# A change to a kernel

A Trainium2 kernel in raw Bass. Each change is traced through the code before it is run; then its result is given, and at the end why.

## The inputs

From the reference program:

~~~python
kernel_name = 'mk_conv_attn_hybrid_d2_conv_nhwc512_r2_d53e91'
~~~

The reference program's inputs, by name, type and shape:

~~~text
x: float32 [4, 32, 32, 256]
L0_conv_W_theta: float32 [256, 32]
L0_conv_b_theta: float32 [32]
L0_conv_W_phi: float32 [256, 32]
L0_conv_b_phi: float32 [32]
L0_conv_W_g: float32 [256, 32]
L0_conv_b_g: float32 [32]
L0_conv_W_out: float32 [32, 256]
L0_conv_b_out: float32 [256]
L1_attn_w_qkv: float32 [768, 256]
L1_attn_w_out: float32 [256, 256]
L1_attn_b_out: float32 [256]
L1_ffn_W_gate: float32 [256, 16]
L1_ffn_W1: float32 [16, 256, 512]
L1_ffn_W2: float32 [16, 512, 256]
~~~

## The kernel

This version passes the check below. Parts that the changes do not touch are left out, as marked.

~~~python
from contextlib import ExitStack
import concourse.bass as bass
from concourse import mybir
P = 128
ALU = mybir.AluOpType
ACT = mybir.ActivationFunctionType
AX = mybir.AxisListType
F32 = mybir.dt.float32
BF16 = mybir.dt.bfloat16
I32 = mybir.dt.int32
U32 = mybir.dt.uint32
HEADS = 8
PINV_ITERS = 6
EPS_LN = 1e-5
QUADS = 4
class Chain:
    def __init__(self, sem, per_pass=0):
        self.sem, self.per_pass, self.n = sem, per_pass, 0
    def link(self, eng, ins, i=None):
        self.n += 1
        ins.then_inc(self.sem, 1)
        eng.wait_ge(self.sem, self.n if i is None else i * self.per_pass + self.n)
    def close(self):
        assert self.n == self.per_pass, ("steps of a pass", self.n)
        self.n = 0
def conv_attn_nystrom_moe_kernel(
    nc, x, w_theta, b_theta, w_phi, b_phi, w_g, b_g, w_out0, b_out0, w_qkv, w_out1, b_out1, w_gate, w1, w2, out,
):
    B, HH, WW, D = x.shape
    N = HH * WW
    T = B * N
    NT = N // P
    TT = T // P
    KC = D // P
    F = w_theta.shape[1]
    HD = D // HEADS
    M = P
    RUN = N // M
    GH = P // HD
    NG = HEADS // GH
    E, _, H = w1.shape
    HC = H // P
    BLOCKS = 2 * T // P + E
    NO_ROW = 4 * T
    HALF = N // 2
# ... lines 46 to 49 left out
    rows_dram = nc.dram_tensor("rows_scratch", (T, D + 2), F32, kind="Internal").ap()
    with ExitStack() as ctx:
        def sb(name, shape, dt=F32):
            return ctx.enter_context(nc.sbuf_tensor(name, shape, dt))
        def sem(name):
            return ctx.enter_context(nc.semaphore(name))
        PS = ctx.enter_context(nc.psum_tensor("PS", [P, 8, 512], F32))
        ident = sb("ident", [P, P])
        stacked_ident = sb("stacked_ident", [P, HD])
        ones = sb("ones", [P, P])
# ... lines 60 to 65 left out
        wo0_sb = low[:, 2560:2816]
        bias_col = sb("bias_col", [P, 1])
        bo0 = low[:, 2816:3072]
        bo1 = low[:, 3072:3328]
        wgate_sb = sb("wgate_sb", [P, KC, E])
        t2 = sb("t2", [P, NT, D])
        logits = sb("logits", [P, TT, E])
        arena = sb("arena", [P, 32 * 1024])
        xs = arena[:, 0:2048].rearrange("p (t d) -> p t d", d=D)
        xb = arena[:, 2048:4096].rearrange("p (t d) -> p t d", d=D)
        x1 = arena[:, 4096:6144].rearrange("p (t d) -> p t d", d=D)
        xn = arena[:, 6144:8192].rearrange("p (t d) -> p t d", d=D)
        xT = arena[:, 8192:10240].rearrange("p (c n) -> p c n", c=KC)
        thT = arena[:, 10240:11264]
        phT = arena[:, 11264:12288]
        gT = arena[:, 12288:13312]
        Pm = arena[:, 13312:15360].rearrange("p (b n) -> p b n", b=2)
        PT = arena[:, 15360:17408].rearrange("p (b n) -> p b n", b=2)
        qT = arena[:, 17408:19456].rearrange("p (c n) -> p c n", c=KC)
        kT = arena[:, 19456:21504].rearrange("p (c n) -> p c n", c=KC)
        x0T = arena[:, 30720:32768].rearrange("p (c n) -> p c n", c=KC)
        gateT = arena[:, 25600:26624]
        v = arena[:, 21504:23552].rearrange("p (t d) -> p t d", d=D)
        RX = arena[:, 23552:25600].rearrange("p (g h r m) -> p g h r m", g=NG, h=GH, r=2)
        AT = arena[:, 26624:27648].rearrange("p (g n) -> p g n", g=NG)
        kl_bd = arena[:, 27648:28672].rearrange("p (g n) -> p g n", g=NG)
        ql_bd = arena[:, 28672:29696].rearrange("p (g n) -> p g n", g=NG)
        misc = low[:, 3328:4352].rearrange("p (a n) -> p a n", a=4)
        g_sb = misc[:, 0, :].rearrange("p (t f) -> p t f", f=F)
# ... lines 95 to 98 left out
        OT = low[:, 4864:5376].rearrange("p (b n) -> p b n", b=2)
        inv_T = arena[:, 30208:30720].rearrange("p (b d) -> p b d", b=2)
        head_sum = sb("head_sum", [P, 2, HEADS])
        head_inv = sb("head_inv", [P, 2, HEADS])
# ... lines 103 to 109 left out
        BW = BLOCKS + 4
        iota_i = sb("iota_i", [P, 256], I32)
        iota_e = sb("iota_e", [P, E])
        iota_blk = sb("iota_blk", [P, BW])
# ... lines 114 to 125 left out
        pos = sb("pos", [P, TT * 2])
        pos_i = sb("pos_i", [P, 3, TT * 2], I32)
        pos_lo = sb("pos_lo", [P, TT * 2], BF16)
        pos_hi = sb("pos_hi", [P, TT * 2], BF16)
        col_e = sb("col_e", [P, 6, E])
        col_ei = sb("col_ei", [P, E], I32)
        total = low[:, 0:512]
        run = low[:, 512:1024]
# ... lines 134 to 138 left out
        ST = 4
# ... lines 140 to 142 left out
        slot = sb("slot", [P, 4, BW])
        slot_i = sb("slot_i", [P, BW], I32)
        pick_i = sb("pick_i", [P, BW], I32)
        token_of = sb("token_of", [P, BW], I32)
        row_of = sb("row_of", [P, BW], I32)
        expert_of = sb("expert_of", [P, BW], I32)
        w1_sb = arena[:, 0:E * KC * H]
        w2_sb = arena[:, E * KC * H:E * (KC * H + HC * D)]
        gather_ix = sb("gather_ix", [P, 4], I32)
        scatter_ix = sb("scatter_ix", [P, 4], I32)
        xg = low[:, 0:4 * (D + 2)].rearrange("p (b d) -> p b d", b=4)
        xgT = low[:, 1040:1552].rearrange("p (b c n) -> p b c n", b=2, c=KC)
# ... lines 155 to 160 left out
        consts_ready = sem("consts_ready")
        tpg_loaded = sem("tpg_loaded")
        weights_loaded = sem("weights_loaded")
        raw_w_loaded = sem("raw_w_loaded")
        prep_mm = sem("prep_mm")
        prep_copied = sem("prep_copied")
        padded = sem("padded")
        pool_chain = Chain(sem("pool_chain"))
        dve_chain0 = Chain(sem("dve_chain0"))
        dve_steps = Chain(sem("dve_steps"), 45)
        dve_chain2 = Chain(sem("dve_chain2"))
        x_loaded = sem("x_loaded")
        xb_ready = sem("xb_ready")
        x1b_ready = sem("x1b_ready")
        x1_done = sem("x1_done")
        bulk_mm = sem("bulk_mm")
        bulk_dve = sem("bulk_dve")
        bulk_act = sem("bulk_act")
        tpg_mm = sem("tpg_mm")
        tpg_ready = sem("tpg_ready")
        gt_mm = sem("gt_mm")
        g_ready = sem("g_ready")
        s_mm = sem("s_mm")
        s_max = sem("s_max")
        s_exp = sem("s_exp")
        t_mm = sem("t_mm")
        t_dve = sem("t_dve")
        t_act = sem("t_act")
        pv_mm = sem("pv_mm")
        ot_ready = sem("ot_ready")
# ... lines 191 to 237 left out
        y_copied = sem("y_copied")
        gate_chain = Chain(sem("gate_chain"), 8)
        gates_made = sem("gates_made")
        gates_stored = sem("gates_stored")
        out_stored = sem("out_stored")
        block = ctx.enter_context(nc.Block())
        pieces = [(p, g, None) for p in ("scores", "transpose", "norm 1", "norm inf", "start") for g in range(NG)]
        pieces += [(k, g, pair) for k in range(PINV_ITERS - 1) for g in range(NG) for pair in range(2)]
        pieces += [(PINV_ITERS - 1, g, None) for g in range(NG)]
        n_pieces = len(pieces)
        assert n_pieces == 4 * NT
        slot_pieces = {h: pieces[NG + 4 * h:NG + 4 * h + 4] for h in range(NT)}
        PIECE_BANK = {n + 1: (7, 1)[n] if n < NG else (1, 6)[n % 2] for n in range(n_pieces)}
        piece_no = {pg: n + 1 for n, pg in enumerate(pieces)}
        BULK = 24
        FIRST = 4
        UNIT_BANK = dict(enumerate([6, 7, 4, 5, 2, 3, 6, 7, 0, 1, 4, 5, 2, 3, 0, 1, 4, 5, 6, 7, 4, 5, 4, 5]))
        UNIT_BANK.update({-4: 4, -3: 5, -2: 6, -1: 7})
        UNIT_PREV = {6: 0, 7: 1, 10: 2, 11: 3, 12: 4, 13: 5, 14: 8, 15: 9, 20: 16, 21: 17, 22: 20, 23: 21}
        mm_count = lambda i, n: i * BULK + (FIRST + n + 1)
        dve_count = lambda i, n: i * (BULK // 2) + (FIRST // 2 + n // 2 + 1)
        act_count = lambda i, n: i * (BULK // 2) + (FIRST // 2 + (n + 1) // 2)
        UNITS = 3 * NT
        RAW = 13312
        def s_banks(u):
            return 4 if NT <= u < 2 * NT else (4, 6)[u % 2]
        passed = {e: sem(f"passed_{e}") for e in ("pool", "pe", "dve", "sp")}
        def apart(eng, name):
            eng.sem_inc(passed[name], 1)
        @block.gpsimd
        def _(pool):
            link = lambda ins: pool_chain.link(pool, ins)
            link(pool.memset(ident[:], 0.0))
            link(pool.affine_select(out=ident[:], in_=ident[:], compare_op=ALU.not_equal, fill=1.0, base=0,
                                    pattern=[[-1, P]], channel_multiplier=1))
            link(pool.memset(stacked_ident[:], 0.0))
            for j in range(QUADS):
                link(pool.affine_select(out=stacked_ident[:], in_=stacked_ident[:], compare_op=ALU.not_equal,
                                        fill=1.0, base=-HD * j, pattern=[[-1, HD]], channel_multiplier=1))
# ... lines 277 to 283 left out
            pool.wait_ge(weights_loaded, 16 * 7)
            pool.sem_inc(xn_free, 1)
            pool_steps = Chain(sem("pool_steps"), 2 * NT)
            def deviation(t, i):
                pool_steps.link(pool, pool.tensor_scalar(aggr[:, t, 2:3], aggr[:, t, 1:2], EPS_LN, None, ALU.add), i)
                return pool.tensor_tensor(aggr[:, t, 3:4], aggr[:, t, 2:3], minus_half[:], ALU.pow)
            def add_bias(j):
                pool.wait_ge(x_loaded, (j + 1) * 16)
                pool.tensor_tensor(xb, xs, bo0.unsqueeze(1).broadcast_to([P, NT, D]), ALU.add).then_inc(xb_ready, 1)
            add_bias(0)
            with pool.Fori(0, B) as i:
                for t in range(NT + 1):
                    if t < NT:
                        pool.wait_ge(x1_done, i * NT + t + 1)
                        apart(pool, "pool")
                        deviation(t, i).then_inc(dev_ready, 1)
                    if t >= 1:
                        pool.wait_ge(xn_ready, i * NT + t)
                        pool.tensor_tensor(x1[:, t - 1, :], x1[:, t - 1, :], bo1, ALU.add).then_inc(x1b_ready, 1)
                add_bias(i + 1)
                for t in range(NT):
                    pool.wait_ge(x2_done, i * NT + t + 1)
                    apart(pool, "pool")
                    deviation(t, i).then_inc(dev2_ready, 1)
                pool_steps.close()
                pool.wait_ge(xn2_ready, (i + 1) * NT)
                of_sample = lambda rows: rows.rearrange("(b t p) d -> b p t d", p=P, t=NT)[i]
                pool.dma_start(of_sample(rows_dram)[:, :, 0:D], xn).then_inc(xn2_stored, 16)
                pool.dma_start(of_sample(out_rows), t2[:]).then_inc(out_stored, 16)
                pool.wait_ge(xn2_stored, (i + 1) * 16)
                pool.wait_ge(out_stored, (i + 1) * 16)
                pool.sem_inc(xn_free, 1)
            def gather(n, b):
                pool.tensor_copy(gather_ix[:, b:b + 1], token_of[:, bass.ds(n, 1)]).then_inc(gix, 1)
                pool.wait_ge(gix, n + 1)
                apart(pool, "pool")
                pool.indirect_dma_start(xg[:, b, :], None, rows_dram,
                                        bass.IndirectOffsetOnAxis(ap=gather_ix[:, b:b + 1], axis=0)).then_inc(xg_loaded[b], 16)
            def add_rows(i, u, again):
# ... lines 323 to 329 left out
                elif again:
                    pool.wait_ge(y_stored[3], i * 16)
                apart(pool, "pool")
                pool.indirect_dma_start(out_rows, bass.IndirectOffsetOnAxis(ap=scatter_ix[:, u:u + 1], axis=0),
                                        y_sb[:, u, :], None, bounds_check=T - 1, oob_is_err=False,
                                        compute_op=ALU.add).then_inc(y_stored[u], 16)
            def scale_tiles(s, b, again):
                pool.wait_ge(hi_ready, s + 1)
                if again:
                    pool.wait_ge(sel_used, s - 1)
                apart(pool, "pool")
                tiles = tile_no[:].rearrange("p t k -> p (t k)")[:, bass.ds(s * (2 * ST), 2 * ST)]
                pool.tensor_tensor(hot_val[:, b, 1], hot_hi[:, b], tiles.unsqueeze(2).broadcast_to([P, 2 * ST, BLOCKS]),
                                   ALU.mult).then_inc(tiles_scaled, 1)
# ... lines 344 to 361 left out
        def _(sp):
            load_x = lambda j: sp.dma_start(xs, x_dram.rearrange("p (b t) d -> b p t d", t=NT)[j]).then_inc(x_loaded, 16)
            load_x(0)
            c = lambda ap: ap.rearrange("(f o) -> f o", o=1)
            for k, (w, b) in enumerate(((w_theta, b_theta), (w_phi, b_phi), (w_g, b_g))):
                sp.dma_start(w_tpg[:, :, F * k:F * k + F], w.rearrange("(c p) f -> p c f", p=P)).then_inc(tpg_loaded, 16)
                sp.dma_start(bias_col[F * k:F * k + F, :], c(b)).then_inc(tpg_loaded, 16)
            sp.dma_start(arena[:, RAW:RAW + 6 * D].rearrange("p (r d) -> p r d", d=D),
                         w_qkv.rearrange("(r p) d -> p r d", p=P)).then_inc(raw_w_loaded, 16)
            sp.dma_start(arena[:, RAW + 6 * D:RAW + 8 * D].rearrange("p (r d) -> p r d", d=D),
                         w_out1.rearrange("(r p) d -> p r d", p=P)).then_inc(raw_w_loaded, 16)
            for dst, src in (
                *[(wo0_sb[F * j:F * j + F, :], w_out0) for j in range(QUADS)],
                (bo0, b_out0.partition_broadcast(P)), (bo1, b_out1.partition_broadcast(P)),
                (wgate_sb[:], w_gate.rearrange("(c p) e -> p c e", p=P)),
            ):
                sp.dma_start(dst, src).then_inc(weights_loaded, 16)
            with sp.Fori(0, B - 1) as i:
                sp.wait_ge(x_loaded, (i + 1) * 16)
                sp.wait_ge(bulk_mm, i * BULK + FIRST)
                sp.wait_ge(xb_ready, i + 1)
                apart(sp, "sp")
                load_x(i + 1)
            sp.wait_ge(x_loaded, B * 16)
            sp.sem_inc(x_loaded, 16)
            sp.wait_ge(sample_done, B)
            sp.wait_ge(xn2_stored, 16 * B)
            sp.wait_ge(gates_made, 1)
            sp.dma_start(rows_dram.rearrange("(t p) d -> p t d", p=P)[:, :, D:D + 2], gates[:]).then_inc(gates_stored, 16)
            for e in range(E):
                sp.dma_start(w1_sb.rearrange("p (e c h) -> p e c h", e=E, c=KC)[:, e],
                             w1.rearrange("e (c p) h -> p e c h", p=P)[:, e]).then_inc(experts_loaded, 16)
                sp.dma_start(w2_sb.rearrange("p (e c d) -> p e c d", e=E, c=HC)[:, e],
                             w2.rearrange("e (c p) d -> p e c d", p=P)[:, e]).then_inc(experts_loaded, 16)
                sp.wait_ge(experts_loaded, 32 * (e + 1))
            for u in range(4):
                sp.wait_ge(y_stored[u], 16 * (BLOCKS // 4))
        def transposes(pe, dst_bank, srcs):
            for n, s in enumerate(srcs):
                mm = pe.transpose(PS[0:s.shape[1], dst_bank, n * P:n * P + s.shape[0]], s, ident[0:s.shape[0], 0:s.shape[0]])
            return mm
        @block.tensor
        def _(pe):
            pe.wait_ge(consts_ready, 1)
            i = 0
            def bulk_free(n):
                if n in UNIT_PREV:
                    last = UNIT_PREV[n]
                    pe.wait_ge(bulk_act if last % 2 else bulk_dve, (act_count if last % 2 else dve_count)(i, last))
            def bulk_done(n):
                pe.wait_ge(bulk_dve, dve_count(i, n))
                pe.wait_ge(bulk_act, act_count(i, n))
            def turn(n, src, half):
                for c in range(KC):
                    bulk_free(n + c)
                    srcs = [src[:, 4 * half + t, c * P:(c + 1) * P] for t in range(4)]
                    transposes(pe, UNIT_BANK[n + c], srcs).then_inc(bulk_mm, 1)
            def project(bank, w, m, half, src):
                for c in range(KC):
                    mm = pe.matmul(PS[0:m, bank, :], w[c], src[:, c, half * 512:half * 512 + 512],
                                   start=c == 0, stop=c == KC - 1)
                return mm
            def project_tpg(half):
                project(6 + half, [w_tpg[:, c, :] for c in range(KC)], 3 * F, half, x0T).then_inc(tpg_mm, 1)
            def turn_g(j):
                pe.wait_ge(tpg_ready, j * 2 + 2)
                apart(pe, "pe")
                for t in range(NT):
                    mm = pe.transpose(PS[:, 0, t * F:(t + 1) * F], gT[0:F, t * P:(t + 1) * P], ident[0:F, 0:F])
                mm.then_inc(gt_mm, 1)
            def scores(u, k):
                b = s_banks(u)
                if k == 0 and u == 2 * NT + 1:
                    pe.wait_ge(pinv_ev, (i + 1) * n_pieces)
                elif k == 0 and NT < u <= 2 * NT:
                    pe.wait_ge(s_exp, i * UNITS + u)
                elif k == 0 and u >= 2:
                    pe.wait_ge(s_exp, i * UNITS + u - 1)
                if u < NT:
                    ops = thT[:, u * P:(u + 1) * P], phT[:, k * 512:(k + 1) * 512]
                elif u < 2 * NT:
                    h = u - NT
                    ops = (ql_bd[:, h // GH, (h % GH) * M:(h % GH + 1) * M],
                           kT[:, h // GH, k * 512:(k + 1) * 512])
                else:
                    t = u - 2 * NT
                    ops = qT[:, k, t * P:(t + 1) * P], kl_bd[:, k, :]
                mm = pe.matmul(PS[:, b + k, :], ops[0], ops[1], start=True, stop=True)
                if k == 1:
                    mm.then_inc(s_mm, 1)
# ... lines 452 to 455 left out
            pe.wait_ge(tpg_loaded, 16 * 6)
            for half in range(2):
                project_tpg(half)
            pe.wait_ge(raw_w_loaded, 32)
            raw = arena[:, RAW:RAW + 8 * D].rearrange("p (r d) -> p r d", d=D)
            for n in range(4):
                srcs = [raw[:, r, c * P:(c + 1) * P] for r in (2 * n, 2 * n + 1) for c in range(KC)]
                transposes(pe, n, srcs).then_inc(prep_mm, 1)
            pe.wait_ge(prep_copied, 4)
            turn_g(0)
            pe.wait_ge(padded, 1)
            for k in range(2):
                scores(0, k)
            pe.wait_ge(weights_loaded, 16 * 7)
            with pe.Fori(0, B) as i:
                def copied(u):
                    pe.wait_ge(t_act, i * UNITS + u + 1)
                    if u >= 2 * NT:
                        pe.wait_ge(t_dve, i * NT + u - 2 * NT + 1)
                def turn_probs(u, k):
                    if k == 0:
                        pe.wait_ge(s_exp, i * UNITS + u + 1)
                        if u >= 1:
                            copied(u - 1)
                    mm = transposes(pe, 2 + k, [Pm[:, u % 2, (4 * k + n) * P:(4 * k + n + 1) * P] for n in range(4)])
                    if k == 1:
                        mm.then_inc(t_mm, 1)
                def turn_inverses(t):
                    pe.wait_ge(inv_ready, i * NT + t + 1)
                    if t == 0:
                        pe.wait_ge(pr_used, i * UNITS + 2 * NT)
                    if t >= 2:
                        pe.wait_ge(ot_ready, i * UNITS + 2 * NT + t - 1)
                    for g in range(NG):
                        for j in range(QUADS):
                            h = g * GH + j
                            mm = pe.matmul(PS[HD * j:HD * j + HD, 0, g * P:(g + 1) * P], head_inv[:, t % 2, h:h + 1].broadcast_to([P, HD]),
                                           ident[:], start=True, stop=True, tile_position=(0, HD * j))
                    mm.then_inc(inv_mm, 1)
                def values(u):
# ... lines 496 to 500 left out
                    if u >= 2 * NT:
                        pe.wait_ge(inv_copied, i * NT + min(u - 2 * NT + 2, NT))
                    pt = lambda n: PT[:, u % 2, n * P:(n + 1) * P]
                    if u < 2 * NT:
                        for r in range(2):
# ... lines 506 to 516 left out
                def finish(u):
# ... lines 518 to 528 left out
                    mm.then_inc(pr_mm, 1)
                def qk(n, r, half):
                    bulk_free(n)
                    project(UNIT_BANK[n], [wT_qkv[:, c, r * P:(r + 1) * P] for c in range(KC)], P, half, xT).then_inc(bulk_mm, 1)
                for k in range(2):
                    scores(1, k)
# ... lines 535 to 568 left out
                def value_rows(n):
                    bulk_free(n)
                    for t2 in range(2):
                        t = 2 * (n - 12) + t2
                        for c in range(KC):
                            mm = pe.matmul(PS[:, UNIT_BANK[n], t2 * D:(t2 + 1) * D], xT[:, c, t * P:(t + 1) * P],
                                           wT_qkv[:, c, 2 * D:3 * D], start=c == 0, stop=c == KC - 1)
                    mm.then_inc(bulk_mm, 1)
# ... lines 577 to 629 left out
                def head_values(hs):
                    pe.wait_ge(pr_used, i * UNITS + NT + hs[-1] + 1)
                    for h in hs:
                        mm = pe.matmul(PS[:, 1, h * HD:(h + 1) * HD], RX[:, h // GH, h % GH, 1, :], W_sb[:, h, :],
                                       start=True, stop=True)
                    return mm
                for k in range(2):
                    scores(2 * NT + 1, k)
                finish(2 * NT - 1)
                head_values(range(HEADS - 2))
                for s in range(NT + 2):
# ... lines 641 to 665 left out
                    if s == NT + 1:
                        project_tpg(1)
                def gate(half):
                    for c in range(KC):
                        mm = pe.matmul(PS[0:E, 2 + half, :], wgate_sb[:, c, :], xT[:, c, half * 512:half * 512 + 512],
                                       start=c == 0, stop=c == KC - 1)
                    mm.then_inc(gate_mm, 1)
                gate(0)
                pe.wait_ge(xn2_ready, (i + 1) * NT)
                turn(22, xn, 1)
                turn_g(i + 1)
                bulk_done(23)
                gate(1)
                for k in range(2):
                    scores(0, k)
                pe.wait_ge(gate_ready, i * 2 + 2)
                apart(pe, "pe")
                for t in range(NT):
                    mm = pe.transpose(PS[:, 1, t * E:(t + 1) * E], gateT[0:E, t * P:(t + 1) * P], ident[0:E, 0:E])
                mm.then_inc(gate_mm, 1)
            pe.wait_ge(hot_ready, 1)
            pe.matmul(PS[:, 0, :], lower_h[:], both, start=True, stop=True)
            pe.matmul(PS[:, 1, :], ones_h[:], both, start=True, stop=True).then_inc(rank_mm, 1)
            def place(s, b, first=False):
                pe.wait_ge(sel_ready, s + 1)
                pe.wait_ge(rows_scaled, s + 1)
                pe.wait_ge(tiles_scaled, s + 1)
                for j in range(2 * ST):
                    mm = pe.matmul(PS[:, 2, 0:2 * BLOCKS], hot_lo[:, b, j, :], hot_val[:, b, :, j, :],
                                   start=first and j == 0, stop=False, skip_group_check=True)
                mm.then_inc(sel_used, 1)
# ... lines 697 to 702 left out
            def turn_rows(b, r, p, m):
                pe.wait_ge(xg_loaded[b], 16 * (r + 1))
                transposes(pe, p, [xg[:, b, c * P:(c + 1) * P] for c in range(KC)]).then_inc(xt_mm, 1)
            def hidden(n, p, e):
                pe.wait_ge(xgT_ready, n + 1)
                pe.wait_ge(experts_loaded, e * 32 + 32)
                for c in range(KC):
                    mm = pe.matmul(PS[:, 2 + p, :], xgT[:, p, c, :], w1_sb[:, bass.ds(e * (KC * H) + c * H, H)],
                                   start=c == 0, stop=c == KC - 1)
                mm.then_inc(h_mm, 1)
            expert = lambda n: pe.value_load(expert_of[0:1, bass.ds(n, 1)], min_val=0, max_val=E - 1)
            pe.transpose(PS[:, 4, 0:P], ident[:], ident[:]).then_inc(ht_mm, 1)
            turn_rows(0, 0, 0, 0)
            turn_rows(1, 0, 1, 1)
# ... lines 717 to 734 left out
        def _(act):
            act.wait_ge(padded, 1)
            act.wait_ge(tpg_loaded, 16 * 6)
            i = 0
            def bulk(n, dst, scale=1.0):
                act.wait_ge(bulk_mm, mm_count(i, n))
                act.activation(dst, PS[:, UNIT_BANK[n], :], ACT.Identity, scale=scale).then_inc(bulk_act, 1)
            def tpg_out(j, half):
                act.wait_ge(tpg_mm, j * 2 + half + 1)
                for k, dst in enumerate((thT, phT, gT)):
                    rows = slice(F * k, F * k + F)
                    ins = act.activation(dst[0:F, half * 512:half * 512 + 512], PS[rows, 6 + half, :], ACT.Identity, bias=bias_col[rows, :])
                ins.then_inc(tpg_ready, 1)
            bulk(-3, x0T[:, 1, 0:512])
            bulk(-1, x0T[:, 1, 512:1024])
            for half in range(2):
                tpg_out(0, half)
            with act.Fori(0, B) as i:
                def exponentials(u):
                    act.wait_ge(s_max, i * UNITS + u + 1)
                    if u >= 2:
                        act.wait_ge(t_mm, i * UNITS + u - 1)
                    src = PS[:, s_banks(u):s_banks(u) + 2, :].rearrange("p b n -> p (b n)")
                    if u < 2 * NT:
                        if u == NT:
                            act.wait_ge(pr_used, i * UNITS + NT)
                        act.activation(Pm[:, u % 2, :], src, ACT.Exp, bias=neg_max[:, u % 2, 0:1],
                                       accum_out=row_sum[:, u % NT:u % NT + 1]).then_inc(s_exp, 1)
                    else:
                        for h in range(HEADS):
                            o = h * M
                            ins = act.activation(Pm[:, u % 2, o:o + M], src[:, o:o + M], ACT.Exp, bias=neg_max[:, u % 2, h:h + 1],
                                                 accum_out=head_sum[:, u % 2, h:h + 1])
                        ins.then_inc(s_exp, 1)
                def turned(u):
                    act.wait_ge(t_mm, i * UNITS + u + 1)
                    if u >= 2:
                        act.wait_ge(pv_mm, i * UNITS + u - 1)
                    if u < 2 * NT:
                        act.copy(PT[:, u % 2, :], PS[:, 2:4, :].rearrange("p b n -> p (b n)")).then_inc(t_act, 1)
                    else:
                        act.copy(PT[:, u % 2, 0:512], PS[:, 2, :]).then_inc(t_act, 1)
                exponentials(0)
                for s in range(NT):
# ... lines 779 to 797 left out
                    if s + 1 < NT:
                        exponentials(2 * NT + s + 1)
                    turned(2 * NT + s)
                    if s == NT - 1:
                        bulk(17, x0T[:, 1, 0:512])
                bulk(19, xT[:, 1, 0:512])
                bulk(21, x0T[:, 1, 512:1024])
                for half in range(2):
                    tpg_out(i + 1, half)
                act.wait_ge(gate_mm, 3 * i + 1)
                act.activation(gateT[0:E, 0:512], PS[0:E, 2, :], ACT.Identity).then_inc(gate_ready, 1)
                bulk(23, xT[:, 1, 512:1024])
            act.wait_ge(probs_in, 1)
            act.activation(probs, probs, ACT.Exp)
            act.activation(gates[:], gates[:], ACT.Exp).then_inc(probs_exp, 1)
            def scale_rows(s, b, again):
                act.wait_ge(hi_ready, s + 1)
                if again:
                    act.wait_ge(sel_used, s - 1)
                for k in range(2):
                    ins = act.activation(hot_val[:, b, 0, k::2, :], hot_hi[:, b, k::2, :], ACT.Copy, scale=row_no[:, k:k + 1])
                ins.then_inc(rows_scaled, 1)
            for b in range(2):
                scale_rows(b, b, False)
# ... lines 822 to 825 left out
            act.activation(hb[:, 0, :], PS[:, 2, :], ACT.Gelu).then_inc(gelu_done, 1)
            with act.Fori(0, BLOCKS // 4) as i:
                for u in range(4):
                    n = i * 4 + u
                    act.wait_ge(h_mm, n + 2)
                    act.wait_ge(ht_mm, n + 1)
                    act.activation(hb[:, 1 - u % 2, :], PS[:, 3 - u % 2, :], ACT.Gelu).then_inc(gelu_done, 1)
        @block.vector
        def _(dve):
            dve.memset(arena[:, 10240:12288], 0.0)
            dve_chain0.link(dve, dve.memset(arena[:, 27648:29696], 0.0))
            dve.memset(small[:, 0:1], 0.0).then_inc(padded, 1)
            i = 0
            def bulk(n, dst, scale=None):
                dve.wait_ge(bulk_mm, mm_count(i, n))
                src = PS[:, UNIT_BANK[n], :]
                if scale is not None:
                    cp = dve.tensor_scalar(dst, src, scale, None, ALU.mult)
                else:
                    cp = dve.tensor_copy(dst, src)
                cp.then_inc(bulk_dve, 1)
            def maxima(u, pass_no=None):
                dve.wait_ge(s_mm, (i if pass_no is None else pass_no) * UNITS + u + 1)
                if u >= 2:
                    dve.wait_ge(s_exp, i * UNITS + u - 1)
                src = PS[:, s_banks(u):s_banks(u) + 2, :].rearrange("p b n -> p (b n)")
                dst = neg_max[:, u % 2, 0:1]
                if u >= 2 * NT:
                    src, dst = src.rearrange("p (h m) -> p h m", m=M), neg_max[:, u % 2, :]
                dve.tensor_reduce(dst, src, AX.X, ALU.max, negate=True).then_inc(s_max, 1)
            def g_out(j):
                dve.wait_ge(gt_mm, j + 1)
                dve.tensor_copy(misc[:, 0, :], PS[:, 0, 0:NT * F]).then_inc(g_ready, 1)
            bulk(-4, x0T[:, 0, 0:512])
            bulk(-2, x0T[:, 0, 512:1024])
            for n in range(4):
                dve.wait_ge(prep_mm, n + 1)
                for r in (2 * n, 2 * n + 1):
                    src = PS[:, n, (r % 2) * D:(r % 2 + 1) * D].rearrange("p (c m) -> p c m", c=KC)
                    dst = wT_qkv[:, :, r * P:(r + 1) * P] if r < 6 else wT_out1[:, :, (r - 6) * P:(r - 5) * P]
                    cp = dve.tensor_copy(dst, src)
                cp.then_inc(prep_copied, 1)
            g_out(0)
            maxima(0)
            dve.wait_ge(consts_ready, 2)
            dve.tensor_copy(iota_e[:], iota_i[:, 0:E])
            dve.tensor_scalar(iota_blk[:], iota_i[:, 0:BW], float(P), None, ALU.mult)
            dve.tensor_copy(iota_lo[:], iota_i[:, 0:P])
            dve.tensor_copy(iota_hi[:], iota_i[:, 0:BLOCKS])
            dve.tensor_copy(tile_no[:], iota_i[:, 0:TT].unsqueeze(2).broadcast_to([P, TT, 2]))
            for k in range(2):
                dve.tensor_scalar(row_no[:, k:k + 1], iota_i[:, 255:256], 2.0, float(k + 1), ALU.mult, ALU.add)
            dve.memset(zero_col[:], 0.0)
            dve.tensor_copy(lower_h[:], lower[:])
            dve_chain0.link(dve, dve.tensor_copy(ones_h[:], ones[:]))
            with dve.Fori(0, B) as i:
                link = lambda ins: dve_steps.link(dve, ins, i)
                def inverses(t):
                    u = 2 * NT + t
                    dve.wait_ge(s_exp, i * UNITS + u + 1)
                    if t >= 2:
                        dve.wait_ge(inv_mm, i * NT + t - 1)
                    dve.reciprocal(head_inv[:, t % 2, :], head_sum[:, u % 2, :]).then_inc(inv_ready, 1)
                def turned(t):
                    u = 2 * NT + t
                    dve.wait_ge(t_mm, i * UNITS + u + 1)
                    dve.wait_ge(pv_mm, i * UNITS + u - 1)
                    dve.tensor_copy(PT[:, u % 2, 512:1024], PS[:, 3, :]).then_inc(t_dve, 1)
                def out_t(u):
                    dve.wait_ge(pv_mm, i * UNITS + u + 1)
                    if u >= 2:
                        dve.wait_ge(pr_mm, i * UNITS + u - 1)
                    if u < 2 * NT:
                        dve.tensor_copy(OT[:, u % 2, 0:P], PS[:, 0, 0:P]).then_inc(ot_ready, 1)
                    else:
                        dve.wait_ge(inv_copied, i * NT + u - 2 * NT + 1)
                        dve.tensor_tensor(OT[:, u % 2, :], PS[:, 0, 256:512], inv_T[:, u % 2, :], ALU.mult).then_inc(ot_ready, 1)
                def moments(row, t, done):
                    link(dve.bn_stats(stats[:, 0:6], row))
                    apart(dve, "dve")
                    dve.bn_aggr(aggr[:, t, 0:2], stats[:, 0:6]).then_inc(done, 1)
                def norm(row, t):
                    return dve.tensor_scalar(xn[:, t, :], row, aggr[:, t, 0:1], aggr[:, t, 3:4], ALU.subtract, ALU.mult)
                def t2_row(t):
                    return t2[:, t, :]
                def norm0(t):
                    dve.wait_ge(dev_ready, i * NT + t + 1)
                    norm(x1[:, t, :], t).then_inc(xn_ready, 1)
                def norm1(t):
                    dve.wait_ge(dev2_ready, i * NT + t + 1)
                    norm(t2_row(t), t).then_inc(xn2_ready, 1)
                def rows0(t):
                    u = t
                    link(dve.reciprocal(row_inv[:, t:t + 1], row_sum[:, t:t + 1]))
                    dve.wait_ge(pr_mm, i * UNITS + u + 1)
                    dve.scalar_tensor_tensor(x1[:, t, :], PS[:, 1, 0:D], row_inv[:, t:t + 1], xb[:, t, :],
                                             ALU.mult, ALU.add).then_inc(pr_used, 1)
                    dve.wait_ge(pr_used, i * UNITS + u + 1)
                    moments(x1[:, t, :], t, x1_done)
                def rows1(t):
                    u = 2 * NT + t
                    dve.wait_ge(pr_mm, i * UNITS + u + 1)
                    dve.wait_ge(x1b_ready, i * NT + t + 1)
                    dve.tensor_tensor(t2_row(t), PS[:, 1, 0:D], x1[:, t, :], ALU.add).then_inc(pr_used, 1)
                    dve.wait_ge(pr_used, i * UNITS + u + 1)
                    apart(dve, "dve")
                    moments(t2_row(t), t, x2_done)
# ... lines 933 to 954 left out
                for c in range(KC):
                    ins = dve.tensor_reduce(xm[:, c, :], xT[:, c, :].rearrange("p (m r) -> p m r", r=RUN), AX.X, ALU.add)
                ins.then_inc(xm_ready, 1)
                bulk(8, qT[:, 0, 512:1024], scale=HD ** -0.5)
                bulk(10, kT[:, 0, 512:1024])
                dve.wait_ge(lm_mm, i + 1)
                for j in range(GH):
# ... lines 962 to 964 left out
                    dve.tensor_scalar(kl_bd[rows, :, j * M:(j + 1) * M], sums[:, 1], 1.0 / RUN, None, ALU.mult)
                dve.tensor_scalar(q_lm.rearrange("p g m -> p (g m)"), PS[:, 6, 0:NG * M], HD ** -0.5 / RUN, None, ALU.mult).then_inc(lm_ready, 1)
                scale_c = small[:, 8:16]
                heads = lambda ap: ap.rearrange("p (h m) -> p h m", m=M)
# ... lines 969 to 983 left out
                def inverse_piece(p, g, pair):
                    k = piece_no[(p, g, pair)]
                    dve.wait_ge(pinv_mm, i * n_pieces + k)
                    done = lambda ins: ins.then_inc(pinv_ev, 1)
                    A, bank = RX[:, g, :, 1, :], PS[:, PIECE_BANK[k], :]
                    if p == "transpose":
# ... lines 990 to 1002 left out
                    elif p < PINV_ITERS - 1:
                        src = bank.rearrange("p (h r m) -> p h r m", r=2, m=M)
                        mine = RX[:, g, 2 * pair:2 * pair + 2]
                        dve.tensor_copy(mine[:, :, 0, :], src[:, :, 0, :])
                        done(dve.tensor_tensor(mine[:, :, 1, :], src[:, :, 1, :], mine[:, :, 1, :], ALU.add))
                    else:
                        done(dve.tensor_tensor(A, heads(bank), A, ALU.add))
                for s in range(NT + 2):
# ... lines 1011 to 1013 left out
                    if s >= 2:
                        h = s - 2
                        link(dve.reciprocal(row_inv[:, h:h + 1], row_sum[:, h:h + 1]))
                        dve.wait_ge(pr_mm, i * UNITS + NT + h + 1)
                        dve.tensor_scalar(W_sb[:, h, :], PS[:, 0, 256:256 + HD], row_inv[:, h:h + 1], None, ALU.mult).then_inc(pr_used, 1)
                    mine = slot_pieces.get(s, [])
                    for piece in mine[0:1]:
# ... lines 1021 to 1044 left out
                        bulk(20, x0T[:, 0, 512:1024])
                    if 1 <= s <= NT:
                        out_t(2 * NT + s - 1)
                    if s + 2 < NT:
                        maxima(2 * NT + s + 2)
                    if s >= 2:
                        rows1(s - 2)
                        if s >= 3:
                            norm1(s - 3)
                norm1(NT - 1)
                bulk(22, xT[:, 0, 512:1024])
                g_out(i + 1)
                dve.wait_ge(gate_mm, 3 * i + 2)
                dve.tensor_copy(gateT[0:E, 512:1024], PS[0:E, 3, :]).then_inc(gate_ready, 1)
                maxima(0, i + 1)
                dve.wait_ge(gate_mm, 3 * i + 3)
                link(dve.tensor_copy(logits[:, bass.ds(i * NT, NT), :].rearrange("p t e -> p (t e)"), PS[:, 1, 0:NT * E]))
                dve.memset(small[:, 4:5], 0.0).then_inc(sample_done, 1)
                dve_steps.close()
            link = lambda ins: dve_chain2.link(dve, ins)
            spread = lambda ap, n: ap.unsqueeze(2).broadcast_to([ap.shape[0], ap.shape[1], n])
            for t in range(TT):
                ins = dve.max(out=top[:, t, :], in_=logits[:, t, :])
            link(ins)
            dve.tensor_tensor(gates[:], top[:, :, 0:2], spread(top[:, :, 0], 2), ALU.subtract)
            dve.tensor_tensor(probs, logits[:], spread(top[:, :, 0], E), ALU.subtract).then_inc(probs_in, 1)
            for t in range(TT):
                ins = dve.max_index(out=top_i[:, t, :], in_max=top[:, t, :], in_values=logits[:, t, :])
            link(ins)
            link(dve.tensor_copy(pick[:], top_i[:, :, 0:2]))
            link(dve.tensor_tensor(oh.rearrange("p t k e -> p (t k) e"), iota_e[:].unsqueeze(1).broadcast_to([P, 2 * TT, E]),
                                   spread(pick[:].rearrange("p t k -> p (t k)"), E), ALU.is_equal))
            by_t = lambda ap: ap.rearrange("p (t e) -> p t e", e=E)
            dve.tensor_tensor(by_t(both), oh[:, :, 0, :], oh[:, :, 1, :], ALU.add).then_inc(hot_ready, 1)
            dve.wait_ge(probs_exp, 1)
# ... lines 1080 to 1082 left out
            dve.wait_ge(rank_mm, 1)
            by_e = lambda ap: ap.rearrange("p (e t) -> p e t", e=E)
            counts = PS[:, 1, :].rearrange("p (t e) -> p e t", e=E)
            link(dve.tensor_copy(by_e(total), counts))
            link(dve.tensor_tensor_scan(run, total, zero_col[:].broadcast_to([P, TT * E]), 0.0, ALU.add, ALU.add))
            link(dve.tensor_tensor(total, run, total, ALU.subtract))
            first, last = by_e(total)[:, :, 0], by_e(run)[:, :, TT - 1]
            link(dve.tensor_tensor(col_e[:, 0, :], last, first, ALU.subtract))
            link(dve.tensor_scalar(col_ei[:], col_e[:, 0, :], float(P - 1), None, ALU.add))
            link(dve.tensor_scalar(col_ei[:], col_ei[:], 7, 7, ALU.logical_shift_right, ALU.logical_shift_left))
            link(dve.tensor_copy(col_e[:, 1, :], col_ei[:]))
            link(dve.tensor_tensor_scan(col_e[:, 2, :], col_e[:, 1, :], zero_col[:].broadcast_to([P, E]), 0.0, ALU.add, ALU.add))
            link(dve.tensor_tensor(col_e[:, 3, :], col_e[:, 2, :], col_e[:, 1, :], ALU.subtract))
            link(dve.tensor_tensor(col_e[:, 4, :], col_e[:, 3, :], first, ALU.subtract))
            link(dve.tensor_tensor(by_e(total), by_e(total), spread(col_e[:, 4, :], TT), ALU.add))
            link(dve.tensor_tensor(by_t(run), by_t(PS[:, 0, :]), by_e(total).rearrange("p e t -> p t e"), ALU.add))
            link(dve.tensor_tensor(weighed, oh, by_t(run).unsqueeze(2).broadcast_to([P, TT, 2, E]), ALU.mult))
            link(dve.tensor_reduce(pos[:], weighed.rearrange("p t k e -> p (t k) e"), AX.X, ALU.add))
            link(dve.tensor_copy(pos_i[:, 0], pos[:]))
            dve.tensor_scalar(pos_i[:, 1], pos_i[:, 0], P - 1, None, ALU.bitwise_and)
            link(dve.tensor_scalar(pos_i[:, 2], pos_i[:, 0], 7, None, ALU.logical_shift_right))
            dve.tensor_copy(pos_lo[:], pos_i[:, 1])
            link(dve.tensor_copy(pos_hi[:], pos_i[:, 2]))
            def select(s, b, again):
                mine = bass.ds(s * (2 * ST), 2 * ST)
                row_of_all = lambda ap, n: ap[:].unsqueeze(1).broadcast_to([P, 2 * ST, n])
                if again:
                    dve.wait_ge(rows_scaled, s - 1)
                    dve.wait_ge(tiles_scaled, s - 1)
                    dve.wait_ge(sel_used, s - 1)
                dve.tensor_tensor(hot_hi[:, b], row_of_all(iota_hi, BLOCKS), spread(pos_hi[:, mine], BLOCKS),
                                  ALU.is_equal).then_inc(hi_ready, 1)
                dve.tensor_tensor(hot_lo[:, b], row_of_all(iota_lo, P), spread(pos_lo[:, mine], P), ALU.is_equal).then_inc(sel_ready, 1)
# ... lines 1116 to 1128 left out
            link(dve.tensor_scalar(slot[:, 1, :], slot[:, 0, :], 0.0, float(NO_ROW), ALU.is_equal, ALU.mult))
            dve.tensor_scalar(token_of[:], slot_i[:], 1, None, ALU.logical_shift_right).then_inc(tokens_ready, 1)
            link(dve.tensor_scalar(pick_i[:], slot_i[:], 1, None, ALU.bitwise_and))
            link(dve.tensor_copy(slot[:, 3, :], token_of[:]))
# ... lines 1133 to 1138 left out
            def rows_turned(n, p, u, chain):
                dve.wait_ge(xt_mm, n + 1)
                chain(dve.tensor_tensor(gate_parts[:, u, :], xg[:, u, D:D + 2],
                                        pick_of[:, bass.ds(n, 1), :].rearrange("p o k -> p (o k)"), ALU.mult))
                chain(dve.tensor_tensor(slot_gate[:, u:u + 1], gate_parts[:, u, 0:1], gate_parts[:, u, 1:2], ALU.add))
                dve.tensor_copy(xgT[:, p].rearrange("p c n -> p (c n)"), PS[:, p, 0:D]).then_inc(xgT_ready, 1)
            rows_turned(0, 0, 0, link)
            rows_turned(1, 1, 1, link)
            def expert_copies(i, u, again):
                n, p = i * 4 + u, u % 2
                dve.wait_ge(ht_mm, n + 2)
                dve.tensor_copy(hT[:, p].rearrange("p c n -> p (c n)"), PS[:, 4 + p, :]).then_inc(hT_ready, 1)
                dve.wait_ge(h_mm, n + 1)
                rows_turned(n + 2, p, (u + 2) % 4, lambda ins: gate_chain.link(dve, ins, i))
                dve.wait_ge(y_mm, n + 1)
                if again:
                    dve.wait_ge(y_stored[u], i * 16)
                dve.tensor_scalar(y_sb[:, u, :], PS[:, 6 + p, 0:D], slot_gate[:, u:u + 1], None, ALU.mult).then_inc(y_copied, 1)
            for u in range(4):
                expert_copies(0, u, False)
# ... lines 1159 to 1163 left out
_INS = ['x', 'L0_conv_W_theta', 'L0_conv_b_theta', 'L0_conv_W_phi', 'L0_conv_b_phi', 'L0_conv_W_g', 'L0_conv_b_g',
        'L0_conv_W_out', 'L0_conv_b_out', 'L1_attn_w_qkv', 'L1_attn_w_out', 'L1_attn_b_out', 'L1_ffn_W_gate',
        'L1_ffn_W1', 'L1_ffn_W2']
_OUTS = [((4, 32, 32, 256), 'float32')]
def kernel(**inputs):
# ... lines 1169 to 1174 left out
    for name in _INS:
        a = _np.ascontiguousarray(inputs[name])
        arrays[f"in_{name}_dram"] = a
        args.append(nc.dram_tensor(f"in_{name}_dram", a.shape, _mybir.dt.from_np(a.dtype), kind="ExternalInput").ap())
    for i, (shape, dtype) in enumerate(_OUTS):
        dt = _mybir.dt.from_np(_np.dtype(dtype))
        args.append(nc.dram_tensor(f"out_{i}_dram", shape, dt, kind="ExternalOutput").ap())
# ... lines 1182 to 1185 left out
~~~

## The check

Each version is built for the chip and then run in the instruction-level simulator with its race detector on. The run must end, and the outputs must be finite and agree with the reference within bounds. A version can fail by a data race, a semaphore race, a deadlock, NaN or inf, wrong values, a read of memory that it has not written, or a refusal by the build. The simulator fills memory that was never written with NaN and refuses most reads of bytes that still belong to an earlier tile. The race detector takes semaphore waits and drains, with what follows from them, as order. Queue order serves between TensorE's matmuls and transposes, except in the row-tile case below; on another engine it does not order a compute instruction's write after an earlier compute instruction's read, whatever the distance. It also counts as data races, when nothing orders them, two engines on one PSUM bank and 32-partition quadrant, reads included; two matmuls from different row tiles of one tiling mode into one bank and quadrant; and two Pool instructions in which different Q7 cores both read or both write the same 16 partitions, the cores being counted from each operand's start partition. A wait on an engine's compute instruction covers its earlier compute instructions. Most reads of SBUF or PSUM bytes last written under another tensor's name are refused, padding included.

## Change 1, to the kernel above

~~~diff
--- before.py
+++ after.py
@@ -7,11 +7,13 @@
 AX = mybir.AxisListType
 F32 = mybir.dt.float32
 BF16 = mybir.dt.bfloat16
+F32R = mybir.dt.float32r
 I32 = mybir.dt.int32
 U32 = mybir.dt.uint32
 HEADS = 8
 PINV_ITERS = 6
 EPS_LN = 1e-5
+HIGH_BITS = -4096
 QUADS = 4
 class Chain:
     def __init__(self, sem, per_pass=0):
@@ -76,9 +78,10 @@
         x1 = arena[:, 4096:6144].rearrange("p (t d) -> p t d", d=D)
         xn = arena[:, 6144:8192].rearrange("p (t d) -> p t d", d=D)
         xT = arena[:, 8192:10240].rearrange("p (c n) -> p c n", c=KC)
-        thT = arena[:, 10240:11264]
-        phT = arena[:, 11264:12288]
-        gT = arena[:, 12288:13312]
+        theta_parts = sb("theta_parts", [P, N], F32R)
+        phi_parts = sb("phi_parts", [P, N], F32R)
+        uppers = arena[:, 10240:11264]
+        tpgT = arena[:, 12288:13312]
         Pm = arena[:, 13312:15360].rearrange("p (b n) -> p b n", b=2)
         PT = arena[:, 15360:17408].rearrange("p (b n) -> p b n", b=2)
         qT = arena[:, 17408:19456].rearrange("p (c n) -> p c n", c=KC)
@@ -178,6 +181,9 @@
         bulk_act = sem("bulk_act")
         tpg_mm = sem("tpg_mm")
         tpg_ready = sem("tpg_ready")
+        uppers_ready = sem("uppers_ready")
+        parts_dve = sem("parts_dve")
+        parts_act = sem("parts_act")
         gt_mm = sem("gt_mm")
         g_ready = sem("g_ready")
         s_mm = sem("s_mm")
@@ -427,8 +433,11 @@
                 pe.wait_ge(tpg_ready, j * 2 + 2)
                 apart(pe, "pe")
                 for t in range(NT):
-                    mm = pe.transpose(PS[:, 0, t * F:(t + 1) * F], gT[0:F, t * P:(t + 1) * P], ident[0:F, 0:F])
+                    mm = pe.transpose(PS[:, 0, t * F:(t + 1) * F], tpgT[2 * F:3 * F, t * P:(t + 1) * P], ident[2 * F:3 * F, 2 * F:3 * F])
                 mm.then_inc(gt_mm, 1)
+            def parts_ready(j):
+                pe.wait_ge(parts_dve, j * 2 + 2)
+                pe.wait_ge(parts_act, j * 2 + 2)
             def scores(u, k):
                 b = s_banks(u)
                 if k == 0 and u == 2 * NT + 1:
@@ -438,7 +447,7 @@
                 elif k == 0 and u >= 2:
                     pe.wait_ge(s_exp, i * UNITS + u - 1)
                 if u < NT:
-                    ops = thT[:, u * P:(u + 1) * P], phT[:, k * 512:(k + 1) * 512]
+                    ops = theta_parts[:, u * P:(u + 1) * P], phi_parts[:, k * 512:(k + 1) * 512]
                 elif u < 2 * NT:
                     h = u - NT
                     ops = (ql_bd[:, h // GH, (h % GH) * M:(h % GH + 1) * M],
@@ -464,6 +473,7 @@
             pe.wait_ge(prep_copied, 4)
             turn_g(0)
             pe.wait_ge(padded, 1)
+            parts_ready(0)
             for k in range(2):
                 scores(0, k)
             pe.wait_ge(weights_loaded, 16 * 7)
@@ -676,6 +686,7 @@
                 turn_g(i + 1)
                 bulk_done(23)
                 gate(1)
+                parts_ready(i + 1)
                 for k in range(2):
                     scores(0, k)
                 pe.wait_ge(gate_ready, i * 2 + 2)
@@ -741,14 +752,21 @@
                 act.activation(dst, PS[:, UNIT_BANK[n], :], ACT.Identity, scale=scale).then_inc(bulk_act, 1)
             def tpg_out(j, half):
                 act.wait_ge(tpg_mm, j * 2 + half + 1)
-                for k, dst in enumerate((thT, phT, gT)):
-                    rows = slice(F * k, F * k + F)
-                    ins = act.activation(dst[0:F, half * 512:half * 512 + 512], PS[rows, 6 + half, :], ACT.Identity, bias=bias_col[rows, :])
-                ins.then_inc(tpg_ready, 1)
+                act.activation(tpgT[0:3 * F, half * 512:half * 512 + 512], PS[0:3 * F, 6 + half, :], ACT.Identity,
+                               bias=bias_col[0:3 * F, :]).then_inc(tpg_ready, 1)
+            def parts(j, half):
+                cols = slice(half * 512, half * 512 + 512)
+                act.wait_ge(uppers_ready, j * 2 + half + 1)
+                act.copy(theta_parts[0:F, cols], uppers[0:F, cols])
+                act.copy(theta_parts[F:2 * F, cols], uppers[0:F, cols])
+                act.copy(phi_parts[0:F, cols], uppers[F:2 * F, cols])
+                act.copy(phi_parts[2 * F:3 * F, cols], uppers[F:2 * F, cols]).then_inc(parts_act, 1)
             bulk(-3, x0T[:, 1, 0:512])
             bulk(-1, x0T[:, 1, 512:1024])
             for half in range(2):
                 tpg_out(0, half)
+            for half in range(2):
+                parts(0, half)
             with act.Fori(0, B) as i:
                 def exponentials(u):
                     act.wait_ge(s_max, i * UNITS + u + 1)
@@ -804,9 +822,11 @@
                 bulk(21, x0T[:, 1, 512:1024])
                 for half in range(2):
                     tpg_out(i + 1, half)
+                parts(i + 1, 0)
                 act.wait_ge(gate_mm, 3 * i + 1)
                 act.activation(gateT[0:E, 0:512], PS[0:E, 2, :], ACT.Identity).then_inc(gate_ready, 1)
                 bulk(23, xT[:, 1, 512:1024])
+                parts(i + 1, 1)
             act.wait_ge(probs_in, 1)
             act.activation(probs, probs, ACT.Exp)
             act.activation(gates[:], gates[:], ACT.Exp).then_inc(probs_exp, 1)
@@ -832,7 +852,6 @@
                     act.activation(hb[:, 1 - u % 2, :], PS[:, 3 - u % 2, :], ACT.Gelu).then_inc(gelu_done, 1)
         @block.vector
         def _(dve):
-            dve.memset(arena[:, 10240:12288], 0.0)
             dve_chain0.link(dve, dve.memset(arena[:, 27648:29696], 0.0))
             dve.memset(small[:, 0:1], 0.0).then_inc(padded, 1)
             i = 0
@@ -853,6 +872,16 @@
                 if u >= 2 * NT:
                     src, dst = src.rearrange("p (h m) -> p h m", m=M), neg_max[:, u % 2, :]
                 dve.tensor_reduce(dst, src, AX.X, ALU.max, negate=True).then_inc(s_max, 1)
+            def parts(j, half):
+                cols = slice(half * 512, half * 512 + 512)
+                dve.wait_ge(tpg_ready, j * 2 + half + 1)
+                dve.tensor_scalar(uppers[0:2 * F, cols].bitcast(I32), tpgT[0:2 * F, cols].bitcast(I32), HIGH_BITS, None,
+                                  ALU.bitwise_and).then_inc(uppers_ready, 1)
+                dve.wait_ge(uppers_ready, j * 2 + half + 1)
+                for dst, quarters, rows in ((theta_parts, (2, 3), slice(0, F)), (phi_parts, (1, 3), slice(F, 2 * F))):
+                    for q in quarters:
+                        ins = dve.tensor_tensor(dst[F * q:F * q + F, cols], tpgT[rows, cols], uppers[rows, cols], ALU.subtract)
+                ins.then_inc(parts_dve, 1)
             def g_out(j):
                 dve.wait_ge(gt_mm, j + 1)
                 dve.tensor_copy(misc[:, 0, :], PS[:, 0, 0:NT * F]).then_inc(g_ready, 1)
@@ -865,6 +894,8 @@
                     dst = wT_qkv[:, :, r * P:(r + 1) * P] if r < 6 else wT_out1[:, :, (r - 6) * P:(r - 5) * P]
                     cp = dve.tensor_copy(dst, src)
                 cp.then_inc(prep_copied, 1)
+            for half in range(2):
+                parts(0, half)
             g_out(0)
             maxima(0)
             dve.wait_ge(consts_ready, 2)
@@ -1051,8 +1082,10 @@
                         rows1(s - 2)
                         if s >= 3:
                             norm1(s - 3)
+                parts(i + 1, 0)
                 norm1(NT - 1)
                 bulk(22, xT[:, 0, 512:1024])
+                parts(i + 1, 1)
                 g_out(i + 1)
                 dve.wait_ge(gate_mm, 3 * i + 2)
                 dve.tensor_copy(gateT[0:E, 512:1024], PS[0:E, 3, :]).then_inc(gate_ready, 1)
~~~

### Trace

1. The diff in order.
   - New names: `F32R`, and `HIGH_BITS = -4096`.
   - `thT`, `phT` and `gT` go. `theta_parts` and `phi_parts` arrive (own tensors, [128, 1024] F32R), with `uppers` = arena 10240:11264 and `tpgT` = arena 12288:13312.
   - Three semaphores: `uppers_ready`, `parts_dve`, `parts_act`.
   - `turn_g` transposes `tpgT[2F:3F]` with `ident[2F:3F, 2F:3F]` into bank 0. `parts_ready(j)` is new on PE.
   - `scores` for u < NT reads the parts. `parts_ready` is called before `scores(0, k)` in the prologue and at the end of each pass.
   - ACT `tpg_out` becomes one activation over 96 partitions. ACT `parts` makes four copies per half.
   - The DVE memset of arena 10240:12288 goes. DVE `parts` adds one AND and four subtracts per half, called in the prologue and in the loop.

2. Sizes: the output shape gives D=256, N=1024, NT=8, B=4. `wo0_sb[F * j:F * j + F, :]` over four quads gives F=32, so 3F=96.

3. Is every row of the K=128 operands written, now that the zero padding is gone? `theta_parts`: ACT writes 0:32 and 32:64 with theta's upper part; DVE `quarters` (2, 3) write 64:96 and 96:128 with the remainder. `phi_parts`: ACT writes 0:32 and 64:96; DVE (1, 3) write 32:64 and 96:128. Each half covers 512 columns, so all 128x1024 values are written under their own names. The removed memset padded only `thT` and `phT`. `padded` is still incremented by the small memset behind the kept one.

4. Is the sum right? Quadrant by quadrant, theta is (U, U, L, L) and phi is (U, L, U, L), so the contraction gives UU + UL + LU + LL = (U+L)(U+L). -4096 is 0xFFFFF000, which leaves 11 stored mantissa bits; the remainder x - U is exact in fp32 and has at most 12 significant bits. The split suits a reduced float32r format. The Trainium skill does not state float32r's mantissa width, so a small doubt remains. Both matmul operands are F32R, and their producers write F32R. The output is 512 fp32 columns, one bank.

5. Is the AND legal? Input and output are both bitcast to I32 in SBUF and the immediate is an integer, like `P - 1` in `pos_i`. The Trainium skill's page on DVE scalar operands says bit-vector mode passes the lane raw and takes the immediate as a raw 32-bit pattern. How the builder packs a negative integer is not printed; an int32 immediate of -4096 is natural.

6. Quadrants of the subtract: for theta, `tpgT[0:32]` and `uppers[0:32]`; for phi, `tpgT[32:64]` and `uppers[32:64]`. Both SBUF inputs start in one quadrant, so the hang rule of the Trainium skill's VectorE page does not apply. The output starts at 32, 64 or 96 with 32 rows, legal starts.

7. DVE read after its own write: the AND increments `uppers_ready`, and `dve.wait_ge(uppers_ready, j * 2 + half + 1)` stands before the subtracts. Values for j=0: 1, 2; j=2: 5, 6; j=4: 9, 10. ACT waits on the same values. Only DVE increments this semaphore, only DVE `parts_dve`, only ACT `parts_act`. PE waits for 2, 4, ..., 10, which are the totals after both halves. No second source can meet a wait.

8. ACT `tpg_out`: output `tpgT[0:96]`, input `PS[0:96, 6 + half, :]`, bias `bias_col[0:96]`, filled by the three DMAs behind `tpg_loaded` 96. One increment per half as before. `turn_g` waits for j*2+2. Its operand starts at partition 64 with K=32, and `ident[64:96, 64:96]` is a true identity on the same rows.

9. Does that transpose, now from row tile 64, meet another row tile of its mode in bank 0? Printed writers of bank 0 are the raw transposes (K=128), the inverses (K=128, 32-column tiles), bulk units 8 and 14 and the rank matmul (K=128). The E-row gate transposes go to bank 1. Within `turn_g` all eight use row tile 64. `values` and `finish` are partly left out; `g_sb` and `PT` have 128 rows, and the projection printed in `rows0` lands in bank 1. No printed pair collides.

10. Can the next pass overwrite `tpgT` while it is read? ACT `tpg_out(i+1, 0)` waits for `tpg_mm`, which PE issues after its `parts_ready(i)` and after `turn_g(i)`. Those waits cover the DVE reads and the ordered PE transposes. Closed by `act.wait_ge(tpg_mm, j * 2 + half + 1)`.

11. Can DVE overwrite `uppers` under ACT's copies or its own earlier subtracts? `parts(i+1, 0)` follows `maxima(0, i)`, whose `s_mm` wait comes after PE's `parts_ready(i)`. Both kinds of read are covered. Halves use separate columns. The writes of `theta_parts` and `phi_parts` come after `tpg_mm` of pass i+1, and PE matmuls complete in order, so conv scores of pass i are done. ACT and DVE write separate quadrants.

12. End of kernel: SP loads experts over arena 0:32768 after `sample_done` = 4. ACT's last reads of `uppers` are in `parts(4, 1)`. PE waits for `parts_act` 10, then scores give `s_mm`, DVE `maxima(0, 4)` waits, and only then `sample_done` rises. The DVE reads come earlier still. Ordered.

13. Deadlock in the prologue? PE issues `project_tpg` ahead of `turn_g(0)`; ACT does bulk -3, -1, `tpg_out` twice, then `parts`. DVE does the four prep copies, which need only PE, then `parts`. PE `turn_g(0)` needs `prep_copied` 4 and `tpg_ready` 2; `parts_ready(0)` comes after. No cycle.

14. Deadlock at the end of a pass? DVE `parts(i+1, 0)` needs `tpg_out(i+1, 0)`, which follows `bulk(21)` and the projection in the s loop, where PE needs out_t and rows1 work already queued earlier on DVE. It does not need norm1(7). Then norm1(7) gives `xn2_ready`, PE turns 22 and 23, DVE takes bulk 22 and `parts(…, 1)`. ACT `parts(…, 0)` needs only the first AND; then gate half 0, bulk 23, then the second copies. PE's `bulk_done(23)` and `parts_ready` wait on work that DVE and ACT reach without them. DVE's `g_out` and its wait for `gate(1)` depend on PE before `parts_ready`. For i=0, 2 and 3 only the offsets change. The s loop's lines 641 to 665 are left out, but no new wait enters them.

15. PSUM: new instructions touch no bank. Unit 23 in bank 5 is still drained by `bulk_done(23)` ahead of scores in banks 4 and 5. `dve_steps` keeps 45 links, since `parts` uses none.

16. Space: growth is 2 x 4096 = 8192 bytes per partition. The total cannot be formed because many allocations are left out; `low` seems to hold the turned weights (`wo0_sb` starts at 2560), which leaves room.

17. Weighing: no fault was found. The riskiest new access is DVE's rewrite of `uppers` while ACT might still copy, closed by `pe.wait_ge(parts_act, j * 2 + 2)` followed by `maxima`'s `s_mm` wait. Remaining doubts are SBUF space, the negative immediate and float32r rounding. The forecast is a pass.

Verdict before the run: it passes the check (chance of passing: 85 in 100).

### Result

The version passed the check.

## Why change 1 passed

A near version was refused by the build:

~~~text
AssertionError: tensor_scalar on nc.gpsimd: op0=bitwise_and and op1=bypass must each be one of bypass, add, subtract, mult, max, min, is_equal, is_gt, is_ge, is_le, is_lt, the Pool engine's TENSOR_SCALAR op set (neuron-cc: NCC_IXCG966 "Instruction engine check failed (Pool)"; a bit-vector op pair is a Vector-engine-only form there, NCC_IBIR766). not_equal and the bit-vector ops run on nc.vector.tensor_scalar; divide, pow, mod and abs_max on neither engine's tensor_scalar
  line 273, in conv_attn_nystrom_moe_kernel: @block.gpsimd
  line 306, in _: upper_parts(0, half)
  line 303, in upper_parts: upper(pool, thT[F:2 * F, cols], tpgT[0:F, cols])
[cut]
~~~

From that version to this one (the hunks that bear on the fault; 9 others are left out):

~~~diff
--- before.py
+++ after.py
@@ -269,6 +271,4 @@
         def apart(eng, name):
             eng.sem_inc(passed[name], 1)
-        def upper(eng, dst, src):
-            return eng.tensor_scalar(dst.bitcast(I32), src.bitcast(I32), HIGH_BITS, None, ALU.bitwise_and)
         @block.gpsimd
         def _(pool):
@@ -297,12 +297,4 @@
                 pool.wait_ge(x_loaded, (j + 1) * 16)
                 pool.tensor_tensor(xb, xs, bo0.unsqueeze(1).broadcast_to([P, NT, D]), ALU.add).then_inc(xb_ready, 1)
-            def upper_parts(j, half):
-                cols = slice(half * 512, half * 512 + 512)
-                pool.wait_ge(tpg_ready, j * 2 + half + 1)
-                apart(pool, "pool")
-                upper(pool, thT[F:2 * F, cols], tpgT[0:F, cols])
-                upper(pool, phT[2 * F:3 * F, cols], tpgT[F:2 * F, cols]).then_inc(parts_pool, 1)
-            for half in range(2):
-                upper_parts(0, half)
             add_bias(0)
             with pool.Fori(0, B) as i:
@@ -321,6 +313,4 @@
                     deviation(t, i).then_inc(dev2_ready, 1)
                 pool_steps.close()
-                for half in range(2):
-                    upper_parts(i + 1, half)
                 pool.wait_ge(xn2_ready, (i + 1) * NT)
                 of_sample = lambda rows: rows.rearrange("(b t p) d -> b p t d", p=P, t=NT)[i]
@@ -765,8 +755,17 @@
                 act.activation(tpgT[0:3 * F, half * 512:half * 512 + 512], PS[0:3 * F, 6 + half, :], ACT.Identity,
                                bias=bias_col[0:3 * F, :]).then_inc(tpg_ready, 1)
+            def parts(j, half):
+                cols = slice(half * 512, half * 512 + 512)
+                act.wait_ge(uppers_ready, j * 2 + half + 1)
+                act.copy(theta_parts[0:F, cols], uppers[0:F, cols])
+                act.copy(theta_parts[F:2 * F, cols], uppers[0:F, cols])
+                act.copy(phi_parts[0:F, cols], uppers[F:2 * F, cols])
+                act.copy(phi_parts[2 * F:3 * F, cols], uppers[F:2 * F, cols]).then_inc(parts_act, 1)
             bulk(-3, x0T[:, 1, 0:512])
             bulk(-1, x0T[:, 1, 512:1024])
             for half in range(2):
                 tpg_out(0, half)
+            for half in range(2):
+                parts(0, half)
             with act.Fori(0, B) as i:
                 def exponentials(u):
@@ -873,14 +873,13 @@
                     src, dst = src.rearrange("p (h m) -> p h m", m=M), neg_max[:, u % 2, :]
                 dve.tensor_reduce(dst, src, AX.X, ALU.max, negate=True).then_inc(s_max, 1)
-            def parts(j, half, link):
+            def parts(j, half):
                 cols = slice(half * 512, half * 512 + 512)
                 dve.wait_ge(tpg_ready, j * 2 + half + 1)
-                upper(dve, thT[0:F, cols], tpgT[0:F, cols])
-                link(upper(dve, phT[0:F, cols], tpgT[F:2 * F, cols]))
-                for dst, x, high in ((thT[2 * F:3 * F, cols], tpgT[0:F, cols], thT[0:F, cols]),
-                                     (phT[F:2 * F, cols], tpgT[F:2 * F, cols], phT[0:F, cols]),
-                                     (thT[3 * F:4 * F, cols], tpgT[0:F, cols], thT[0:F, cols]),
-                                     (phT[3 * F:4 * F, cols], tpgT[F:2 * F, cols], phT[0:F, cols])):
-                    ins = dve.tensor_tensor(dst, x, high, ALU.subtract)
+                dve.tensor_scalar(uppers[0:2 * F, cols].bitcast(I32), tpgT[0:2 * F, cols].bitcast(I32), HIGH_BITS, None,
+                                  ALU.bitwise_and).then_inc(uppers_ready, 1)
+                dve.wait_ge(uppers_ready, j * 2 + half + 1)
+                for dst, quarters, rows in ((theta_parts, (2, 3), slice(0, F)), (phi_parts, (1, 3), slice(F, 2 * F))):
+                    for q in quarters:
+                        ins = dve.tensor_tensor(dst[F * q:F * q + F, cols], tpgT[rows, cols], uppers[rows, cols], ALU.subtract)
                 ins.then_inc(parts_dve, 1)
             def g_out(j):
~~~

The change needs the upper 12 significant bits of theta and phi in two quadrants each, so one place to break is which engine does the masking. `dve.tensor_scalar(uppers[0:2 * F, cols].bitcast(I32), ...` with `ALU.bitwise_and` runs on the Vector engine. The near version gave half of this work to Pool, in `upper(pool, thT[F:2 * F, cols], tpgT[0:F, cols])` and the matching call for `phT`. The build stopped there: op0=bitwise_and is outside the Pool engine's TENSOR_SCALAR set, and the bit-vector ops run on `nc.vector.tensor_scalar`. That rule comes from the message.

Here one AND over 64 partitions makes both upper parts, and ACT only copies them into place with `act.copy`, an ordinary operation.

The new handoff is also ordered. `uppers_ready` stands between the AND and both its readers, DVE's subtracts and ACT's copies. `parts_dve` and `parts_act` gate the scores. All four quadrants of both operands are written, so the products sum to (U+L)(U+L). For reuse, `parts_ready` precedes `scores(0, k)`, whose `s_mm` DVE awaits in `maxima` before the next AND. Dropping any of these waits is not run.

On a chip. No chip run of this version is shown, and a pass in the simulator leaves that open.

The trace in hindsight. The forecast was right. Step 5 decided it: it checked the AND as a Vector instruction on I32 views, the point where the near version was refused. Step 7 closes the handoff, and steps 10 and 11 close the reuse.

Steps 9 and 15 are false in detail. Step 9, "Printed writers of bank 0 are the raw transposes", gives a list that omits `turn_rows(0, 0, 0, 0)`, which transposes into bank 0 with K=128; its conclusion stands. Step 15, "new instructions touch no bank": the new `tpg_out` activation reads banks 6 and 7 and the new `turn_g` transposes write bank 0.

Step 9 leaned on the partly unseen `values` and `finish`, step 14 on unseen loop lines, and step 16 guessed at space. The pass settles its doubts on space, the negative immediate and float32r precision for this check only.

To carry over. When a change splits values by masking bits, check that the engine issuing the bitwise `tensor_scalar` accepts it (Vector does, Pool does not), then check the semaphore from the mask to each reader and back before the scratch is rewritten.
